# Pacing of the token-row scatter into the expert table on the GpSimd queue: completion waits replaced by memsets

A Trainium2 kernel in raw Bass, reviewed for correctness before it was run.

## The reference

~~~python
import numpy as np
import jax
import jax.numpy as jnp
def _softmax(x, axis=-1):
    return jax.nn.softmax(x, axis=axis)
def _gelu(x):
    return jax.nn.gelu(x, approximate=True)
def _silu(x):
    return jax.nn.silu(x)
def _sigmoid(x):
    return jax.nn.sigmoid(x)
def _layernorm(x, axis=-1, eps=1e-05):
    m = jnp.mean(x, axis=axis, keepdims=True)
    v = jnp.var(x, axis=axis, keepdims=True)
    return (x - m) / jnp.sqrt(v + eps)
def _scatter_add(tgt, idx, src, axis=0):
    return tgt.at[idx].add(src)
def _segment_sum(src, seg, n):
    return jax.ops.segment_sum(src, seg, n)
kernel_name = 'mk_flamingo_gated_d2_seqx_r8_934323'
def setup_inputs(seed: int=0):
    np.random.seed(seed)
    _w = jnp.asarray
    def _rec_inputs():
        import jax
        import jax.numpy as jnp
        _rk = jax.random.key(seed)
        x = 4.136e-05 + 0.9999 * jax.random.normal(jax.random.fold_in(_rk, 1), (4, 512, 128), jnp.float32)
        _lenS = 512 - jax.random.randint(jax.random.fold_in(_rk, 7), (4,), 0, max(1, 512 // 4) + 1, jnp.int32)
        _lenS2 = 77 - jax.random.randint(jax.random.fold_in(_rk, 8), (4,), 0, max(1, 77 // 4) + 1, jnp.int32)
        _ctx_1024P = jax.random.normal(jax.random.fold_in(_rk, 11), (4, 16, 128), jnp.float32)
        _ctx_1024c = jax.random.dirichlet(jax.random.fold_in(_rk, 511), 0.3 * jnp.ones((16,), jnp.float32), (4, 77))
        _ctx_1024t = jnp.einsum('bsk,bkd->bsd', _ctx_1024c, _ctx_1024P)
        _ctx_1024t = _ctx_1024t * jax.lax.rsqrt(jnp.mean(jnp.square(_ctx_1024t)) + 1e-12) * 0.953939
        ctx_1024 = -0.000125008 + 0.999885 * (_ctx_1024t + 0.3 * jax.random.normal(jax.random.fold_in(_rk, 611), (4, 77, 128), jnp.float32))
        _validS = jnp.arange(512)[None, :] < _lenS[:, None]
        _validS2 = jnp.arange(77)[None, :] < _lenS2[:, None]
        _causal = jnp.tril(jnp.ones((512, 512), dtype=bool))
        mask_1x1xSxS2_bk1 = jnp.broadcast_to(_validS2[0:1, None, None, :], (1, 1, 512, 77))
        _g = jax.random.normal(jax.random.fold_in(_rk, 9001), (2, 2), jnp.float32)
        _g = jnp.sign(_g) * jnp.maximum(jnp.abs(_g), 1.0) + (_g == 0) * 1.0
        g_xattn = _g[0]
        g_ffn = _g[1]
        return (x, ctx_1024, mask_1x1xSxS2_bk1, g_xattn, g_ffn)
    x, ctx_1024, mask_1x1xSxS2_bk1, g_xattn, g_ffn = _rec_inputs()
    def _L0_xattn_setup():
        import jax, jax.numpy as jnp
        import numpy as np
        B, TB, TH, D = (32, 128, 32, 128)
        key = jax.random.key(seed)
        kb, kh, kw = jax.random.split(key, 3)
        b = jax.random.normal(kb, (B, TB, D), dtype=jnp.float32)
        h = jax.random.normal(kh, (B, TH, D), dtype=jnp.float32)
        W_b = jax.random.normal(kw, (1, D, D), dtype=jnp.float32) * (1.0 / np.sqrt(D))
        return {'b': b, 'h': h, 'W_b': W_b}
    _L0_xattn_all = _L0_xattn_setup()
    _L0_xattn_in = {k: v for k, v in _L0_xattn_all.items() if k in ('W_b',)}
    del _L0_xattn_all
    def _L0_ffn_setup():
        import jax, jax.numpy as jnp
        import numpy as np
        QMAX = 127.0
        def _ste_round(v):
            return v + jax.lax.stop_gradient(jnp.round(v) - v)
        def _act_fake_quant(x, clip_factor):
            scale = jax.nn.sigmoid(clip_factor) * jnp.max(jnp.abs(x)) / QMAX
            return jnp.clip(_ste_round(x / scale), -QMAX - 1.0, QMAX) * scale
        def _weight_fake_quant(w):
            scale = jnp.max(jnp.abs(w), axis=1, keepdims=True) / QMAX
            return jnp.clip(_ste_round(w / scale), -QMAX - 1.0, QMAX) * scale
        key = jax.random.key(seed)
        k1, k2, k3, k4 = jax.random.split(key, 4)
        B, S, H, I = (8, 1024, 128, 352)
        return {'x': jax.random.normal(k1, (B, S, H), dtype=jnp.float32), 'clip_x': jnp.full((1,), 4.0, dtype=jnp.float32), 'clip_down': jnp.full((1,), 4.0, dtype=jnp.float32), 'w_gate': jax.random.normal(k2, (I, H), dtype=jnp.float32) * 0.02, 'w_up': jax.random.normal(k3, (I, H), dtype=jnp.float32) * 0.02, 'w_down': jax.random.normal(k4, (H, I), dtype=jnp.float32) * 0.02}
    _L0_ffn_all = _L0_ffn_setup()
    _L0_ffn_in = {k: v for k, v in _L0_ffn_all.items() if k in ('clip_x', 'clip_down', 'w_gate', 'w_up', 'w_down')}
    del _L0_ffn_all
    def _L1_xattn_setup():
        import jax, jax.numpy as jnp
        import numpy as np
        D_MODEL = 128
        NUM_HEADS = 16
        D_K = D_MODEL // NUM_HEADS
        def _split(x):
            B, S, _ = x.shape
            return x.reshape(B, S, NUM_HEADS, D_K).transpose(0, 2, 1, 3)
        key = jax.random.key(seed)
        ks = jax.random.split(key, 8)
        B, S = (2, 256)
        query = jax.random.normal(ks[0], (B, S, D_MODEL), dtype=jnp.float32)
        k_in = jax.random.normal(ks[1], (B, S, D_MODEL), dtype=jnp.float32)
        value = jax.random.normal(ks[2], (B, S, D_MODEL), dtype=jnp.float32)
        mask = jnp.triu(jnp.ones((S, S), dtype=bool), k=1)[None, None, :, :]
        scale = 1.0 / np.sqrt(D_MODEL)
        W_q = jax.random.normal(ks[3], (D_MODEL, D_MODEL), dtype=jnp.float32) * scale
        W_k = jax.random.normal(ks[4], (D_MODEL, D_MODEL), dtype=jnp.float32) * scale
        W_v = jax.random.normal(ks[5], (D_MODEL, D_MODEL), dtype=jnp.float32) * scale
        W_o = jax.random.normal(ks[6], (D_MODEL, D_MODEL), dtype=jnp.float32) * scale
        return {'query': query, 'key': k_in, 'value': value, 'mask': mask, 'W_q': W_q, 'W_k': W_k, 'W_v': W_v, 'W_o': W_o}
    _L1_xattn_all = _L1_xattn_setup()
    _L1_xattn_in = {k: v for k, v in _L1_xattn_all.items() if k in ('W_q', 'W_k', 'W_v', 'W_o')}
    del _L1_xattn_all
    def _L1_ffn_setup():
        import jax, jax.numpy as jnp
        import numpy as np
        TOP_K = 2
        key = jax.random.key(seed)
        k1, k2, k3, k4 = jax.random.split(key, 4)
        B, S, H, F, E = (2, 256, 128, 352, 8)
        hidden_states = jax.random.normal(k1, (B, S, H), dtype=jnp.float32)
        wqkv = jax.random.normal(k2, (3 * E, H), dtype=jnp.float32) * 0.02
        w1 = jax.random.normal(k3, (E, 2 * F, H), dtype=jnp.float32) * 0.02
        w2 = jax.random.normal(k4, (E, H, F), dtype=jnp.float32) * 0.02
        return {'hidden_states': hidden_states, 'wqkv': wqkv, 'w1': w1, 'w2': w2}
    _L1_ffn_all = _L1_ffn_setup()
    _L1_ffn_in = {k: v for k, v in _L1_ffn_all.items() if k in ('wqkv', 'w1', 'w2')}
    del _L1_ffn_all
    return {'x': x, 'ctx_1024': ctx_1024, 'mask_1x1xSxS2_bk1': mask_1x1xSxS2_bk1, 'g_xattn': g_xattn, 'g_ffn': g_ffn, 'L0_xattn_W_b': _L0_xattn_in['W_b'], 'L0_ffn_clip_x': _L0_ffn_in['clip_x'], 'L0_ffn_clip_down': _L0_ffn_in['clip_down'], 'L0_ffn_w_gate': _L0_ffn_in['w_gate'], 'L0_ffn_w_up': _L0_ffn_in['w_up'], 'L0_ffn_w_down': _L0_ffn_in['w_down'], 'L1_xattn_W_q': _L1_xattn_in['W_q'], 'L1_xattn_W_k': _L1_xattn_in['W_k'], 'L1_xattn_W_v': _L1_xattn_in['W_v'], 'L1_xattn_W_o': _L1_xattn_in['W_o'], 'L1_ffn_wqkv': _L1_ffn_in['wqkv'], 'L1_ffn_w1': _L1_ffn_in['w1'], 'L1_ffn_w2': _L1_ffn_in['w2']}
def reference(x, ctx_1024, mask_1x1xSxS2_bk1, g_xattn, g_ffn, L0_xattn_W_b, L0_ffn_clip_x, L0_ffn_clip_down, L0_ffn_w_gate, L0_ffn_w_up, L0_ffn_w_down, L1_xattn_W_q, L1_xattn_W_k, L1_xattn_W_v, L1_xattn_W_o, L1_ffn_wqkv, L1_ffn_w1, L1_ffn_w2):
    import jax
    import jax.numpy as jnp
    def _L0_xattn_ref(b, h, W_b):
        import jax, jax.numpy as jnp
        import numpy as np
        B, TB, TH, D = (32, 128, 32, 128)
        W = W_b[0]
        hW = jnp.einsum('bqd,de->bqe', h, W)
        scores = jnp.einsum('bqe,bke->bqk', hW, b)
        attn = jax.nn.softmax(scores, axis=-1)
        ctx = jnp.einsum('bqk,bkd->bqd', attn, b)
        return ctx
    def _L0_ffn_ref(x, clip_x, clip_down, w_gate, w_up, w_down):
        import jax, jax.numpy as jnp
        import numpy as np
        QMAX = 127.0
        def _ste_round(v):
            return v + jax.lax.stop_gradient(jnp.round(v) - v)
        def _act_fake_quant(x, clip_factor):
            scale = jax.nn.sigmoid(clip_factor) * jnp.max(jnp.abs(x)) / QMAX
            return jnp.clip(_ste_round(x / scale), -QMAX - 1.0, QMAX) * scale
        def _weight_fake_quant(w):
            scale = jnp.max(jnp.abs(w), axis=1, keepdims=True) / QMAX
            return jnp.clip(_ste_round(w / scale), -QMAX - 1.0, QMAX) * scale
        xq = _act_fake_quant(x, clip_x[0])
        gate = jnp.einsum('bsh,ih->bsi', xq, _weight_fake_quant(w_gate))
        up = jnp.einsum('bsh,ih->bsi', xq, _weight_fake_quant(w_up))
        h = _act_fake_quant(jax.nn.silu(gate) * up, clip_down[0])
        return jnp.einsum('bsi,hi->bsh', h, _weight_fake_quant(w_down))
    def _L1_xattn_ref(query, key, value, mask, W_q, W_k, W_v, W_o):
        import jax, jax.numpy as jnp
        import numpy as np
        D_MODEL = 128
        NUM_HEADS = 16
        D_K = D_MODEL // NUM_HEADS
        def _split(x):
            B, S, _ = x.shape
            return x.reshape(B, S, NUM_HEADS, D_K).transpose(0, 2, 1, 3)
        Q = _split(query @ W_q.T)
        K = _split(key @ W_k.T)
        V = _split(value @ W_v.T)
        scores = jnp.einsum('bhqd,bhkd->bhqk', Q, K) / jnp.sqrt(jnp.float32(D_K))
        scores = jnp.where(mask, -jnp.inf, scores)
        attn_w = jax.nn.softmax(scores, axis=-1)
        attn_w = jnp.nan_to_num(attn_w, nan=0.0)
        out = jnp.einsum('bhqk,bhkd->bhqd', attn_w, V)
        B, _, Sq, _ = out.shape
        merged = out.transpose(0, 2, 1, 3).reshape(B, Sq, D_MODEL)
        return merged @ W_o.T
    def _L1_ffn_ref(hidden_states, wqkv, w1, w2):
        import jax, jax.numpy as jnp
        import numpy as np
        TOP_K = 2
        b, s, h = hidden_states.shape
        E = w1.shape[0]
        mixed = hidden_states @ wqkv.T
        q, k, v = jnp.split(mixed, 3, axis=-1)
        q = q.astype(jnp.float32)
        k = k.astype(jnp.float32)
        v = v.astype(jnp.float32)
        attn = jax.nn.softmax(q[..., :, None] * k[..., None, :], axis=-1)
        logits = jnp.einsum('bsej,bsj->bse', attn, v).reshape(-1, E)
        top_logits, idx = jax.lax.top_k(logits, TOP_K)
        scores = jax.nn.softmax(top_logits.astype(jnp.float32), axis=-1).astype(hidden_states.dtype)
        N = b * s
        x = hidden_states.reshape(N, h)
        token_ids = jnp.repeat(jnp.arange(N), TOP_K)
        expert_ids = idx.reshape(-1)
        x_rep = x[token_ids]
        out = jnp.zeros_like(x_rep)
        for e in range(E):
            h1 = x_rep @ w1[e].T
            a, g = jnp.split(h1, 2, axis=-1)
            he = jax.nn.silu(a) * g @ w2[e].T
            out = out + jnp.where((expert_ids == e)[:, None], he, jnp.zeros((), out.dtype))
        out = out * scores.reshape(-1, 1)
        combined = out.reshape(N, TOP_K, h).sum(axis=1)
        return combined.reshape(b, s, h)
    x = x + jnp.tanh(g_xattn[0]) * _L0_xattn_ref(ctx_1024, _layernorm(x, axis=-1), L0_xattn_W_b)
    x = x + jnp.tanh(g_ffn[0]) * _L0_ffn_ref(_layernorm(x, axis=-1), L0_ffn_clip_x, L0_ffn_clip_down, L0_ffn_w_gate, L0_ffn_w_up, L0_ffn_w_down)
    x = x + jnp.tanh(g_xattn[1]) * _L1_xattn_ref(_layernorm(x, axis=-1), ctx_1024, ctx_1024, mask_1x1xSxS2_bk1, L1_xattn_W_q, L1_xattn_W_k, L1_xattn_W_v, L1_xattn_W_o)
    x = x + jnp.tanh(g_ffn[1]) * _L1_ffn_ref(_layernorm(x, axis=-1), L1_ffn_wqkv, L1_ffn_w1, L1_ffn_w2)
    return x
_drawn_inputs = setup_inputs
def setup_inputs(seed=0):
    import zlib
    import numpy as np
    out = dict(_drawn_inputs(seed))
    spreads = {'g_ffn': (-1.0, 0.6)}
    factors = {'L0_ffn_w_gate': 8.0,
     'L0_ffn_w_up': 8.0,
     'L0_ffn_w_down': 8.0,
     'L1_ffn_wqkv': 8.0,
     'L1_ffn_w1': 8.0,
     'L1_ffn_w2': 8.0}
    for name, (base, spread) in spreads.items():
        noise = np.random.default_rng([zlib.crc32(name.encode()), seed]).standard_normal(out[name].shape)
        drawn = base * np.exp(spread * noise) if base else spread * noise
        out[name] = jnp.asarray(drawn.astype(out[name].dtype))
    for name, factor in factors.items():
        out[name] = (out[name] * factor).astype(out[name].dtype)
    return out
~~~

## The kernel before

This version passed the check below.

Parts that the change does not touch are left out, as marked.

~~~python
from contextlib import ExitStack
import numpy as np
import concourse.bass as bass
from concourse import mybir
F32, BF16, I8, I32, U32, U8 = (mybir.dt.float32, mybir.dt.bfloat16, mybir.dt.int8, mybir.dt.int32,
                               mybir.dt.uint32, mybir.dt.uint8)
ALU = mybir.AluOpType
ACT = mybir.ActivationFunctionType
AX = mybir.AxisListType
P = 128
EPS = 1e-5
QMAX = 127.0
BIG = 1e30
FLOOR = -1e29
TINY = 1e-30
RSQRT_SEED = float(0x5F3759DF)
def flamingo_kernel(nc, x, ctx_rows, ctxT, mask, scal, wbT, w_gate, w_up, w_down,
                    wqT, wkT, wvT, woT, wqkvT, w1T, w2T, out):
    NB, S, D = x.shape
    KS = ctx_rows.shape[1]
    TB = S // P
    NT = NB * TB
    F = w_gate.shape[0]
    FC = [(c * P, min(P, F - c * P)) for c in range((F + P - 1) // P)]
    NF = len(FC)
    E = w1T.shape[0]
    H, DH = 16, 8
    HG = 32 // DH
    GC = HG * KS
    NG = H // HG
    HK = H * KS
    THIRD = (GC + 2) // 3
    HCH = [(g * GC + t * THIRD, min(THIRD, GC - t * THIRD)) for t in range(3) for g in range(NG)]
    HEADS = [(c0 // KS, (c0 + n - 1) // KS) for c0, n in HCH]
    NCH = len(HCH)
    HU = H // 2 * KS
    TOK = NB * S
    TILES_E = TOK // P
    NULL = E * TILES_E
    NTILE = (2 * TOK + E * (P - 1)) // P
    ROW = D + 16
    RING = 8
    XRING = 18
    SENT = (2, 4)
    WARM = 6
    FULL = [-((E * (P - 1) - 2 * S * (b + 1)) // P) for b in (1, 2)]
    PHASES = [(0, FULL[0]), (FULL[0], FULL[1]), (FULL[1], NTILE)]
    NPART = 3
    KM = NPART * H
    KROWS = KM + KS
    HS = S // 2
    TR = NCH // NG
    NOWHERE = 2 * TOK
    tbl = nc.dram_tensor("expert_rows", ((NULL + 1) * P, ROW), F32, kind="Internal").ap()
    planes = nc.dram_tensor("expert_out", (2 * TOK, D), F32, kind="Internal").ap()
    ctx = ExitStack()
    with ctx:
        def sb(name, shape, dt=F32):
            return ctx.enter_context(nc.sbuf_tensor(name, shape, dt))
        def sem(name):
            return ctx.enter_context(nc.semaphore(name))
        duo = ctx.enter_context(nc.psum_tensor("duo", [P, 2, 512], F32))
        bank = [ctx.enter_context(nc.psum_tensor(f"bank{i}", [P, 512], F32)) for i in range(2)] + [duo[:, 0, :], duo[:, 1, :]]
        wide = ctx.enter_context(nc.psum_tensor("wide", [P, 4, 512], F32))
# ... lines 65 to 93 left out
        NH = NB * NF * S
# ... lines 95 to 115 left out
        LAP = NF * P - F
# ... lines 117 to 127 left out
        slot = sb("slot", [P, 2, NT], I32)
        blank = sb("blank", [P, 3, ROW])
        cntf = sb("cntf", [1, E]); cnti = sb("cnti", [1, E], I32); tls = sb("tls", [1, E]); tend = sb("tend", [1, E])
        begin = sb("begin", [1, E + 1]); taken = sb("taken", [1, E]); upto = sb("upto", [1, E + 1]); gain = sb("gain", [1, E])
# ... lines 132 to 158 left out
            sem(n) for n in ("am_ready", "amT_psum", "amr_ready", "amb_psum", "qscale_ready"))
        h8_ready, hb_ready, gu_psum, sil_ready, hid_ready = (
            sem(n) for n in ("h8_ready", "hb_ready", "gu_psum", "sil_ready", "hid_ready"))
        hid8_ready, hidb_ready, dn_psum, dn_ready = sem("hid8_ready"), sem("hidb_ready"), sem("dn_psum"), sem("dn_ready")
        q_psum, q_ready = sem("q_psum"), sem("q_ready")
        sC_psum, max_ready, split_ready, comb_psum, combT_ready, mneg_copied, pick_made = (
            sem(n) for n in ("sC_psum", "max_ready", "split_ready", "comb_psum", "combT_ready", "mneg_copied", "pick_made"))
        sT_psum, pT_ready, pv_psum, e_gate = sem("sT_psum"), sem("pT_ready"), sem("pv_psum"), sem("e_gate")
        ln_ready, rE_ready, oT_ready, wo_psum, xC_ready = (
            sem(n) for n in ("ln_ready", "rE_ready", "oT_ready", "wo_psum", "xC_ready"))
        mix_psum, qkm_ready, qke_ready, gd_ready, ge_ready, ohs_ready, rank_psum, slot_ready = (
            sem(n) for n in ("mix_psum", "qkm_ready", "qke_ready", "gd_ready", "ge_ready", "ohs_ready", "rank_psum", "slot_ready"))
        pay2_ready, mix_read, rank_read = sem("pay2_ready"), sem("mix_read"), sem("rank_read")
        blank_ready, tbl_blank, rows_sent = sem("blank_ready"), sem("tbl_blank"), [sem("rows_sent0"), sem("rows_sent1")]
        turns_ready = sem("turns_ready")
        e_load = [sem(f"e_load{i}") for i in range(XRING)]
        e_scat = [sem(f"e_scat{i}") for i in range(XRING)]
        e_hT_psum, e_hT, e_w1, e_sil, e_hid, e_w2, e_y = (
            sem(n) for n in ("e_hT_psum", "e_hT", "e_w1", "e_sil", "e_hid", "e_w2", "e_y"))
        lap_zero = sem("lap_zero")
        w1_load = [sem(f"w1_load{i}") for i in range(RING)]
        y_load = [sem("y_load0"), sem("y_load1")]
        out_ready, out_sent = sem("out_ready"), sem("out_sent")
        x_v = x.rearrange("b (p j) d -> b p j d", p=P)
        out_v = out.rearrange("b (p j) d -> b p j d", p=P)
        pl_v = planes.rearrange("(k b p j) d -> k b p j d", k=2, b=NB, p=P)
        tbl_v = tbl.rearrange("(p n r) c -> p n (r c)", p=P, r=3)
        quads = [("max", 0, j) for j in range(TB)]
        for b in range(NB):
            for t in range(TR):
                quads.append(("exp", b, t))
                if b + 1 < NB and t < 2:
                    quads += [("max", b + 1, 2 * t), ("max", b + 1, 2 * t + 1)]
        quad_no = {q: n for n, q in enumerate(quads)}
        pairs = [wide[:, 0:2, :], wide[:, 2:4, :], duo[:]]
        def pair(kind, b, k, i):
            return pairs[(2 * quad_no[kind, b, k] + i) % 3]
        def emptied(place):
            kind, b, k = quads[place // 2]
            if kind == "max":
                return max_ready, 2 * (TB * b + k) + place % 2 + 1
            return pT_ready, NG * (TR * b + k) + 2 * (place % 2 + 1)
        def obank(b, half):
            return bank[2] if b == NB - 1 and half else bank[1][:]
        def sbank(b):
            return wide[:, 3, :] if b % 2 else bank[1][:]
        rsqrt_turns = [NB + b for b in range(NB - 1)] + list(range(2 * NB, 3 * NB + 2)) + [4 * NB - 1]
        def keys(t):
            return slice(THIRD * t, THIRD * t + HCH[NG * t][1])
        def xb(b):
            return xs[:, b * TB:(b + 1) * TB, :]
        block = ctx.enter_context(nc.Block())
        @block.sync
        def _(sp):
            for b in range(NB):
                sp.dma_start(xb(b), x_v[b]).then_inc(ld_x[b], 16)
            for w, k in ((w_gate, 0), (w_up, NF)):
                sp.dma_start(wgu[:, k:k + 2, :], w[0:2 * P, :].rearrange("(c p) d -> p c d", p=P)).then_inc(ld_wb, 16)
                sp.dma_start(wgu[0:FC[-1][1], k + 2, :], w[2 * P:F, :]).then_inc(ld_wb, 16)
            sp.dma_start(wd[:], w_down).then_inc(ld_wb, 16)
            for t, w in ((wqT_s, wqT), (wkT_s, wkT), (wvT_s, wvT), (woT_s, woT), (wqkv_s, wqkvT)):
                sp.dma_start(t[:], w).then_inc(ld_wc, 16)
            sp.dma_start(msk[:], mask.rearrange("(p j) k -> p j k", p=P)).then_inc(ld_wc, 16)
            sp.wait_ge(va_ready, 1)
            sp.wait_ge(vblk_zero, 1)
            for c, (c0, n) in enumerate(HCH):
                for hd in range(HEADS[c][0], HEADS[c][1] + 1):
                    a, z = max(c0, hd * KS), min(c0 + n, (hd + 1) * KS)
                    l = hd % HG
                    sp.dma_start(vblk[a - c0:z - c0, c, :, l * DH:(l + 1) * DH],
                                 va[a - hd * KS:z - hd * KS, :, hd * DH:(hd + 1) * DH]).then_inc(vblk_ready, 16)
            w2v = w2_s[:].rearrange("p (e c d) -> p e c d", e=E, c=NF)
            for c, (f0, n) in enumerate(FC):
                sp.dma_start(w2v[P - n:P, :, c, :], w2T[:, f0:f0 + n, :].rearrange("e f d -> f e d")).then_inc(ld_exp, 16)
            def numbers(of, i, n, most):
                _, vs = nc.values_load_multi_w_load_instructions(
                    of[0:1, bass.ds(i, n)], engines=[mybir.EngineType.SP], min_val=0, max_val=most,
                    skip_runtime_bounds_check_because="the vector engine takes the minimum with the last one before it stores them")
                return vs
            def load_w1(i, e):
                if i >= RING:
                    sp.wait_ge(e_w1, i - RING + 1)
                sp.dma_start(w1r[:, i % RING, :], w1T[bass.ds(e, 1), :, :].rearrange("e d f -> d (e f)")).then_inc(w1_load[i % RING], 16)
            def load_x(i, r):
                if i >= XRING:
                    sp.wait_ge(e_scat[i % XRING], 16 * (i // XRING))
                sp.dma_start(mpay[:, i % XRING, :], tbl[bass.ds(r, P), :]).then_inc(e_load[i % XRING], 16)
            for k, (first, end) in enumerate(PHASES):
                sp.wait_ge(turns_ready, k + 1)
                for g in range(first, end, RING):
                    n = min(RING, end - g)
                    es, rs = numbers(expi, g, n, E - 1), numbers(rowi, g, n, NULL * P)
                    ahead = 4 if g == first else 0
                    for m in range(ahead):
                        load_w1(g + m, es[m])
                    if g == first:
                        if k == 0:
                            sp.wait_ge(pv_psum, 2 * (NB - 1))
                            sp.wait_ge(rows_sent[0], 32 * TB)
                            sp.wait_ge(rows_sent[1], 32 * TB)
                        else:
                            sp.wait_ge(rows_sent[(k + 1) % 2], 64 * TB)
                    for m in range(n):
                        if m >= ahead:
                            load_w1(g + m, es[m])
                        load_x(g + m, rs[m])
            for j in range(XRING):
                sp.wait_ge(e_scat[j], 16 * len(range(j, NTILE, XRING)))
            for b in range(NB):
                if b >= 2:
                    sp.wait_ge(out_ready, b - 1)
                for k in range(2):
                    sp.dma_start(yb[:, b % 2, :, k, :], pl_v[k, b]).then_inc(y_load[b % 2], 16)
            for b in range(NB):
                sp.wait_ge(out_ready, b + 1)
                sp.dma_start(out_v[b], xb(b)).then_inc(out_sent, 16)
            sp.wait_ge(out_sent, 16 * NB)
        @block.gpsimd
        def _(pool):
            n_chain = [0]
            def link(ins):
                n_chain[0] += 1
                ins.then_inc(pool_chain, 1)
                pool.wait_ge(pool_chain, n_chain[0])
            link(pool.memset(ident[:], 0.0))
            link(pool.affine_select(out=ident[:], in_=ident[:], compare_op=ALU.not_equal, fill=1.0, base=0,
                                    pattern=[[-1, P]], channel_multiplier=1))
            pool.tensor_copy(identb[:], ident[:]).then_inc(ident_made, 1)
            pool.wait_ge(ident_made, 1)
            pool.memset(wgu[FC[-1][1]:, NF - 1::NF, :], 1.0).then_inc(pads_made, 1)
            pool.wait_ge(pads_made, 1)
            pool.memset(onesf[:], 1.0).then_inc(consts_made, 1)
            pool.wait_ge(consts_made, 1)
            link(pool.affine_select(out=before[:], in_=onesf[:], compare_op=ALU.is_gt, fill=0.0, base=0,
                                    pattern=[[1, P]], channel_multiplier=-1))
            for t, p_, c_, n_ in ((headof, 1, -DH, H),):
                link(pool.memset(t[:], 1.0))
                link(pool.affine_select(out=t[:], in_=t[:], compare_op=ALU.is_ge, fill=0.0, base=0,
                                        pattern=[[c_, n_]], channel_multiplier=p_))
                link(pool.affine_select(out=t[:], in_=t[:], compare_op=ALU.is_ge, fill=0.0, base=DH - 1,
                                        pattern=[[-c_, n_]], channel_multiplier=-p_))
            link(pool.memset(tiny[:], TINY))
            pool.memset(onesb[:], 1.0).then_inc(consts_made, 1)
            pool.wait_ge(consts_made, 2)
            pool.iota(iota8[:], [[0, TB], [1, E]], base=0, channel_multiplier=0, allow_small_or_imprecise_dtypes=True)
            pool.iota(region[:], [[0, TB], [TILES_E * P, E]], base=0, channel_multiplier=0,
                      allow_small_or_imprecise_dtypes=True)
            pool.iota(tokid[:], [[TOK, 2], [S, NB], [1, TB]], base=0, channel_multiplier=TB)
            link(pool.memset(hones[:], 1.0))
            hv = hones[:].rearrange("p t (l d) -> p t l d", l=HG)
            link(pool.affine_select(out=hv, in_=hv, compare_op=ALU.is_ge, fill=0.0, base=0,
                                    pattern=[[THIRD, TR], [-KS, HG], [0, DH]], channel_multiplier=1))
            link(pool.affine_select(out=hv, in_=hv, compare_op=ALU.is_ge, fill=0.0, base=KS - 1,
                                    pattern=[[-THIRD, TR], [KS, HG], [0, DH]], channel_multiplier=-1))
            def rsqrt(n):
                turn_ = rsqrt_turns.index(n) + 1
                pool.wait_ge(stats_ready, turn_)
                y, v, t = rstd[:, n, :], rvp[:], rtp[:]
                link(pool.tensor_scalar(v, mv[:, n, :, 1], EPS, None, ALU.add))
                link(pool.tensor_scalar(y.bitcast(I32), v.bitcast(I32), -0.5, RSQRT_SEED, ALU.mult, ALU.add))
                for k in range(3):
                    link(pool.tensor_tensor(t, y, y, ALU.mult))
                    link(pool.tensor_tensor(t, t, v, ALU.mult))
                    link(pool.tensor_scalar(t, t, -0.5, 1.5, ALU.mult, ALU.add))
                    ins = pool.tensor_tensor(y, y, t, ALU.mult)
                    if k < 2:
                        link(ins)
                ins.then_inc(rstd_ready, 1)
                pool.wait_ge(rstd_ready, turn_)
            for n in rsqrt_turns[0:NB - 1]:
                rsqrt(n)
            pool.wait_ge(gu_psum, 1)
            link(pool.tensor_tensor(partof[:], ident[:, 0:H], ident[:, H:2 * H], ALU.add))
            link(pool.tensor_tensor(partof[:], partof[:], ident[:, 2 * H:KM], ALU.add))
            pool.tensor_tensor(pick[:], partof[:, :, None].broadcast_to([P, H, KS]),
                               ident[:, None, KM:KROWS].broadcast_to([P, H, KS]), ALU.add).then_inc(pick_made, 1)
            link(pool.memset(blank[:], 0.0))
            link(pool.memset(blank[:, :, D:D + 1].bitcast(I32), NOWHERE))
            for k in range(3):
                n = ((NULL + 1) // 3 + 2) // 3
                a, z = k * n, min((k + 1) * n, (NULL + 1) // 3)
                pool.dma_start(tbl_v[:, a:z, :], blank[:].rearrange("p r c -> p (r c)")[:, None, :]
                               .broadcast_to([P, z - a, 3 * ROW])).then_inc(tbl_blank, 16)
            pool.iota(begin[:], [[TILES_E, E + 1]], base=0, channel_multiplier=0, allow_small_or_imprecise_dtypes=True)
            pool.memset(taken[:], 0.0)
            pool.memset(upto[:], 0.0)
            pool.iota(turn[:], [[1, NTILE], [0, E]], base=0, channel_multiplier=0, allow_small_or_imprecise_dtypes=True)
            pool.memset(pay[:], 0.0)
            pool.memset(prior[:, 0, :], 0.0).then_inc(consts_made, 1)
            pool.wait_ge(mneg_ready, 1)
            for k in range(2):
                pool.tensor_copy(comb[:, k, :, KM:KROWS], mneg[:]).then_inc(mneg_copied, 1)
            for n in rsqrt_turns[NB - 1:-1]:
                rsqrt(n)
            def send(b):
                pool.wait_ge(slot_ready, b + 1)
                pool.wait_ge(pay2_ready, b + 1)
                for j in range(TB):
                    for k in range(2):
                        t = b * TB + j
                        if 2 * j + k:
                            pool.wait_ge(rows_sent[b % 2], 32 * TB * (b // 2) + 16 * (2 * j + k))
                        pool.indirect_dma_start(tbl, bass.IndirectOffsetOnAxis(ap=slot[:, k, t:t + 1], axis=0),
                                                pay[:, b % 2, k, j, :], None).then_inc(rows_sent[b % 2], 16)
            pool.wait_ge(tbl_blank, 48)
            for b in range(2):
                send(b)
            last_row = pool.to_reg(NOWHERE - 1)
            def scatter(i):
                pool.wait_ge(e_y, i + 1)
                pool.indirect_dma_start(planes, bass.IndirectOffsetOnAxis(ap=mpay[:, i % XRING, D:D + 1].bitcast(I32), axis=0),
                                        my[:, i % XRING, :], None, bounds_check=last_row, oob_is_err=False).then_inc(e_scat[i % XRING], 16)
            rsqrt(rsqrt_turns[-1])
            for i in range(SENT[0]):
                scatter(i)
            send(2)
            for i in range(SENT[0], SENT[1]):
                scatter(i)
            send(3)
            for i in range(SENT[1], NTILE):
                scatter(i)
        @block.scalar
        def _(act):
            def copy_hT(n, dst):
                act.wait_ge(hT_psum, n + 1)
                act.activation(dst, bank[0][:], ACT.Copy).then_inc(hT_ready, 1)
            act.dma_start(wbT_s[:], wbT).then_inc(ld_ctx, 16)
            act.dma_start(ctxT_s[:], ctxT).then_inc(ld_ctx, 16)
            act.dma_start(scl[:], scal[None, :].broadcast_to([P, 6])).then_inc(ld_scal, 16)
            act.dma_start(ctxr[:], ctx_rows.rearrange("b k d -> k b d")).then_inc(ld_ctxr, 16)
            act.wait_ge(ident_made, 1)
            act.activation(vblk[:].rearrange("p c b d -> p c (b d)"), ident[:, None, :].broadcast_to([P, NCH, P]), ACT.Copy,
                           scale=0.0).then_inc(vblk_zero, 1)
            act.activation(w2_s[0:LAP, :].rearrange("p (e c d) -> p e c d", e=E, c=NF)[:, :, NF - 1, :],
                           ident[0:LAP, None, :].broadcast_to([LAP, E, P]), ACT.Copy, scale=0.0).then_inc(lap_zero, 1)
            act.wait_ge(ld_scal, 16)
            act.activation(th[:, 0:4], scl[:, 0:4], ACT.Tanh).then_inc(act_chain, 1)
            act.activation(th[:, 4:6], scl[:, 4:6], ACT.Tanh, scale=0.5).then_inc(gates_ready, 1)
            act.wait_ge(mA_psum, 1)
            act.activation(mA[:], wide[:, 1, 0:NB * KS], ACT.Copy).then_inc(mA_ready, 1)
            def A0(b):
                if b >= 2:
                    act.wait_ge(sA_psum, b - 1)
                copy_hT(b, hT[:, b % 2, :])
            def A1(b):
                act.wait_ge(nmA_ready, b + 1)
                for j in range(TB):
                    ins = act.activation(pA[:, b, j, :], sbank(b)[:, j * KS:(j + 1) * KS], ACT.Exp, bias=nmA[:, b, j:j + 1])
                ins.then_inc(pA_ready, 1)
            def A2(b):
                act.wait_ge(pTA_psum, b + 1)
                if b >= 2:
                    act.wait_ge(oA_psum, b - 1)
                act.activation(pTA[:, b % 2, :], bank[2][0:KS, :], ACT.Copy).then_inc(pTA_ready, 1)
            def weights_B():
                act.wait_ge(wq8_ready, 1)
                act.activation(wqb[:], wq8[:], ACT.Copy)
                act.activation(wdb[:], wd8[:], ACT.Copy).then_inc(wq_ready, 1)
                act.wait_ge(wT_psum, 1)
                act.wait_ge(wdrow_psum, 1)
                act.activation(wguT[:].rearrange("p c f -> p (c f)"), wide[:, 1, :].bitcast(BF16)[:, 0:2 * NF * P], ACT.Copy)
                for c, (_, n) in enumerate(FC):
                    act.activation(wdT[0:n, c, :], wide[0:n, 2, :].bitcast(BF16)[:, c * P:(c + 1) * P], ACT.Copy)
                act.activation(wdrow[:], wide[:, 2, 2 * P:3 * P], ACT.Copy).then_inc(wT_ready, 1)
            def weights_C():
                act.wait_ge(kv_psum, 1)
                act.wait_ge(hsel_ready, 1)
                for l in range(HG):
                    ins = act.activation(kblk[:, :, l * KS:(l + 1) * KS], wide[:, 1, 0:NB * KS].rearrange("p (b k) -> p b k", b=NB),
                                         ACT.Copy, scale=headsel[:, l:l + 1])
                ins.then_inc(kT_ready, 1)
                act.wait_ge(kv_psum, 2)
                act.activation(va[:], wide[0:KS, 3, :].rearrange("p (b d) -> p b d", b=NB), ACT.Copy).then_inc(va_ready, 1)
            A0(0)
            A0(1)
            A1(0)
            A0(2)
            A2(0)
            A1(1)
            A0(3)
            A2(1)
            A1(2)
            A1(3)
            weights_B()
            A2(2)
            copy_hT(NB, h2T[:, 0, :])
            A2(3)
            copy_hT(NB + 1, h2T[:, 1, :])
            weights_C()
            for b in range(2, NB):
                copy_hT(NB + b, h2T[:, b, :])
            for b in range(NB):
                act.wait_ge(h8_ready, b + 1)
                act.activation(hb[:, b, :], h8[:, b, :], ACT.Copy).then_inc(hb_ready, 1)
            for u in range(NB * NF):
                c, n = u % NF, FC[u % NF][1]
                act.wait_ge(gu_psum, u + 1)
                if u >= 2:
                    act.wait_ge(hid_ready, u - 1)
                act.activation(sil[0:n, u % 2, :], wide[0:n, 2 * (u % 2), :], ACT.Silu, scale=gus[0:n, c:c + 1]).then_inc(sil_ready, 1)
            for b in range(NB):
                act.wait_ge(hid8_ready, b + 1)
                for c, (_, n) in enumerate(FC):
                    act.activation(hidb[0:n, b, c, :], hid8[0:n, b, c, :], ACT.Copy).then_inc(hidb_ready, 1)
            def copy_q(b):
                act.wait_ge(q_psum, b + 1)
                act.activation(qT[:, b, :], bank[1][:], ACT.Copy).then_inc(q_ready, 1)
            for b in range(NB):
                copy_hT(2 * NB + b, hT[:, b % 2, :])
                copy_q(b)
            def copy_comb(b):
                act.wait_ge(comb_psum, b + 1)
                act.activation(combT[0:KROWS, b % 2, :], bank[0][:].bitcast(BF16)[0:KROWS, 0:S], ACT.Copy).then_inc(combT_ready, 1)
            def expT(b, t, pair_no):
                if pair_no == 0:
                    act.wait_ge(sT_psum, TR * b + t + 1)
                    if b == 0 and t == 0:
                        act.wait_ge(dn_psum, NB)
                    if b >= 2 and t == 0:
                        act.wait_ge(pv_psum, 2 * (b - 1))
                for i in range(2):
                    c = NG * t + 2 * pair_no + i
                    w = HCH[c][1]
                    act.activation(pT[0:w, (NCH * b + c) % (2 * NCH), :], pair("exp", b, t, pair_no)[0:w, i, :], ACT.Exp,
                                   scale=float(DH) ** -0.5).then_inc(pT_ready, 1)
            def recip(b, half):
                n = 2 * b + half
                act.wait_ge(pv_psum, n + 1)
                if n >= 2:
                    act.wait_ge(oT_ready, n - 1)
                act.activation(lnS[:, n % 2, :], obank(b, half)[:, HS:S], ACT.Ln, bias=tiny[:]).then_inc(ln_ready, 1)
                act.wait_ge(ln_ready, n + 1)
                act.activation(rE[:, n % 2, :], lnS[:, n % 2, :], ACT.Exp, scale=-1.0).then_inc(rE_ready, 1)
            def router(b, step):
                if step == 0:
                    copy_hT(3 * NB + b, hT[:, b % 2, :])
                    act.wait_ge(h_ready, 3 * NB + b + 1)
                    if b >= 2:
                        act.wait_ge(rows_sent[b % 2], 32 * TB * (b // 2))
                    act.activation(pay[:, b % 2, 1, :, 0:D], pay[:, b % 2, 0, :, 0:D], ACT.Copy).then_inc(pay2_ready, 1)
                if step == 1:
                    act.wait_ge(qkm_ready, b + 1)
                    act.activation(qk[:], qk[:], ACT.Exp).then_inc(qke_ready, 1)
                if step == 2:
                    act.wait_ge(gd_ready, b + 1)
                    act.activation(ge[:], gd[:], ACT.Exp).then_inc(ge_ready, 1)
            act.add_instruction(mybir.InstLoadActFuncSet(name=nc.get_next_instruction_name(), act_func_set_id=6, ins=[], outs=[],
                                                         engine=mybir.EngineType.Activation))
            copy_comb(0)
            for b in range(NB):
                for i in range(2):
                    expT(b, 0, i)
                if b >= 2:
                    router(b - 2, 1)
                if b >= 1:
                    recip(b - 1, 0)
                if 1 <= b < NB - 1:
                    recip(b - 1, 1)
                for i in range(2):
                    expT(b, 1, i)
                if b == NB - 1:
                    recip(b - 1, 1)
                if b >= 2:
                    router(b - 2, 2)
                expT(b, 2, 0)
                if b + 1 < NB:
                    copy_comb(b + 1)
                expT(b, 2, 1)
                if 1 <= b < NB - 1:
                    router(b - 1, 0)
            recip(NB - 1, 0)
            router(NB - 2, 0)
            recip(NB - 1, 1)
            act.add_instruction(mybir.InstLoadActFuncSet(name=nc.get_next_instruction_name(), act_func_set_id=0, ins=[], outs=[],
                                                         engine=mybir.EngineType.Activation))
            router(NB - 2, 1)
            def e_copy_hT(i):
                act.wait_ge(e_hT_psum, i + 1)
                if i >= 2:
                    act.wait_ge(e_w1, i - 1)
                act.activation(mhT[:, i % 2, :], bank[3][:, 0:P], ACT.Copy).then_inc(e_hT, 1)
            def e_tanh(i):
                act.wait_ge(e_gate, i + 1)
                if i >= 2:
                    act.wait_ge(e_hid, i - 1)
                act.activation(mth[:, i % 2], wide[:, 2 * (i % 2), 0:NF * P].rearrange("p (c t) -> p c t", c=NF),
                               ACT.Tanh, scale=0.5).then_inc(e_sil, 1)
            def e_scale(i):
                act.wait_ge(e_w2, i + 1)
                if i >= XRING:
                    act.wait_ge(e_scat[i % XRING], 16 * (i // XRING))
                act.activation(my[:, i % XRING, :], bank[1 + i % 2][:, 0:D], ACT.Copy,
                               scale=mpay[:, i % XRING, D + 1:D + 2]).then_inc(e_y, 1)
            def first(i):
                e_copy_hT(i)
                e_copy_hT(i + 1)
            def tile(i, end):
                if i + 2 < end:
                    e_copy_hT(i + 2)
                if i + 1 < end:
                    e_tanh(i + 1)
                e_scale(i)
                if i == 2:
                    router(NB - 1, 0)
                if i == 4:
# ... lines 564 to 900 left out
        def _(dve):
# ... lines 902 to 1131 left out
            def router(b, step, half=None):
                pb = pay[:, b % 2]
                if step == 0:
                    if b >= 2:
                        dve.wait_ge(rows_sent[b % 2], 32 * TB * (b // 2))
                    normalise(3 * NB + b, pb[:, 0, :, 0:D])
                if step == 1 and half in (None, 0):
# ... lines 1139 to 1288 left out
def kernel(**inputs):
# ... lines 1290 to 1310 left out
    args = [nc.dram_tensor(f"in_{n}", a.shape, _mybir.dt.from_np(a.dtype), kind="ExternalInput").ap() for n, a in arrays.items()]
    out = nc.dram_tensor("out_0", (4, 512, 128), _mybir.dt.float32, kind="ExternalOutput").ap()
# ... lines 1313 to 1316 left out
~~~

## The change

`send(b)` scatters a batch's token rows into the DRAM table `expert_rows` with eight indirect DMAs. The version before waited for each DMA to complete before issuing the next. Now the eight are issued without those round trips, with a short GpSimd memset of the spent `blank` buffer between neighbours as spacing. Consumers still wait for the whole batch's total on `rows_sent`.

~~~diff
--- before.py
+++ after.py
@@ -355,12 +355,12 @@
                 pool.wait_ge(pay2_ready, b + 1)
                 for j in range(TB):
                     for k in range(2):
                         t = b * TB + j
-                        if 2 * j + k:
-                            pool.wait_ge(rows_sent[b % 2], 32 * TB * (b // 2) + 16 * (2 * j + k))
                         pool.indirect_dma_start(tbl, bass.IndirectOffsetOnAxis(ap=slot[:, k, t:t + 1], axis=0),
                                                 pay[:, b % 2, k, j, :], None).then_inc(rows_sent[b % 2], 16)
+                        if 2 * j + k < 2 * TB - 1:
+                            pool.memset(blank[:], 0.0)
             pool.wait_ge(tbl_blank, 48)
             for b in range(2):
                 send(b)
             last_row = pool.to_reg(NOWHERE - 1)
~~~

## The check

The check is the build for the chip, then a run in the instruction-level simulator with its race detector on. The run must end, and the outputs must be finite and agree with the reference within bounds. The ways it can end:

A. it passes
B. a data race: two accesses to the same memory (SBUF, PSUM or DRAM) that nothing orders, a PSUM bank conflict among them
C. a semaphore race: a wait that different increments can meet, or an increment or clear that is not ordered with a wait and can change what the wait sees
D. deadlock or hang: instructions wait on each other for ever, whether the build finds the cycle, the simulator stops, or the run times out
E. NaN or inf turns up in an output or on the way
F. wrong values: finite, but they differ from the reference by more than the check allows
G. a read of memory that was never written or still holds another tile's data, or an access out of bounds
H. the build refuses the kernel: no space, an operand or instruction that the hardware rules do not allow, or a check of the builder such as low-precision accumulation
I. the chip stops the program with an error

## The review, before the run

**Semaphore counts.** TB = 4, so `send(b)` issues 8 DMAs of 16 on `rows_sent[b % 2]`, 128 per batch.
- The remaining visible waits ask only for whole batches. SP uses `32 * TB` = 128 on both semaphores before phase 0, then `64 * TB` = 256. ACT and DVE use `32 * TB * (b // 2)`, which is 128 for b = 2 and 3.
- 128 is reached only when all eight DMAs have landed, whatever their order. The removed waits were the only visible ones at an intermediate value.
- Batch 2's increments cannot mix with batch 0's. `send(2)` waits `pay2_ready` ≥ 3, and ACT's `router(2, 0)` raises that only after `rows_sent[0]` ≥ 128. Batch 3 against batch 1 is the same.
- Several DMAs on one semaphore with a wait for the total already occur: `tbl_blank` (three, waited at 48, also on this queue) and the two `y_load` copies per batch.

**DRAM `tbl`.** The eight scatters may now be in flight together.
- Each (token, k) has its own slot, so their rows are disjoint.
- The passing version already overlapped such accesses. The last DMA of `send(0)` and the first of `send(1)` use different semaphores, and no visible wait on `rows_sent` stands between them.
- Phase 0 loads of `tbl[bass.ds(r, P)]` are not ordered with all of `send(2)`. Consecutive `scatter(i)` into `planes` also have no wait on each other. The detector must therefore be going by real rows.
- Blanking finishes first: `pool.wait_ge(tbl_blank, 48)`.

**Sources `pay` and `slot`.**
- `pay[:, b % 2]` is rewritten for b + 2 by DVE (`normalise`) and by ACT (the copy into plane 1). Both wait for 128.
- `slot[:, k, t:t + 1]` has its own column for each t.

**Table readers.** Phase 0 needs both semaphores at 128. Phases 1 and 2 need 256 on semaphore 0 and then on semaphore 1. These waits still cover every row a tile needs.

**Queue capacity.** The blanking DMAs already put 128 × 43 = 5504 runs in flight on this queue. Eight scatters of 128 rows are fewer.

**Deadlock.** Only waits were removed and no increment was lost. The GpSimd stream gets 7 short memsets per send.

**The new writes to `blank`.** Its only visible readers are the three `tbl_blank` DMAs, complete before `send(0)`. Erasing the NOWHERE column afterwards does no harm. Shape, dtype and engine match the earlier memset.

**Least trusted place.** The seven `pool.memset(blank[:], 0.0)` calls per send are same-engine writes to the same bytes with no `link` between them.
- Elsewhere the GpSimd code links dependent steps, including the earlier pair of `blank` memsets, which was also write-after-write.
- A detector that demands a semaphore for every same-engine conflict would report this pair.
- Against that, the Trainium skill's GPSIMD reference says each core owns fixed partitions and takes instructions in sequence. The hazard it describes is reading what another core wrote. Here every core rewrites zeros over its own partitions and nobody reads them.
- The kernel already relies on in-order GpSimd completion: `taken`, `upto` and `pay` are covered only by the later `consts_made` increment and other later increments on that queue.
- No line closes this fully, so a race report is the main alternative.

**Numerics and NaN.** The table contents are the same, and no tile reads a row before its batch total.

Chances: A 0.51, B 0.36, C 0.05, D 0.02, E 0.01, F 0.02, G 0.01, H 0.01, I 0.01.

Forecast: A

## The result

The version failed with a data race.

~~~text
RaceCondition: Single-core race (core 0)
WRITE(blank) without proper synchronization with prior op WRITE(blank) which is Pool instruction #166, but this WRITE is only synchronized with Pool instructions through #164.
Prior Instruction I-1075 :  PL Memset out=[dt.float32@blank_set:[[432, 128], [1, 432]]] mode=Const constant=0 
Current Instruction I-1079 :  PL Memset out=[dt.float32@blank_set:[[432, 128], [1, 432]]] mode=Const constant=0 
~~~

## The repair

A later version passed the same check. Against the failing version:

~~~diff
--- before.py
+++ after.py
@@ -353,19 +353,19 @@
             def send(b):
                 pool.wait_ge(slot_ready, b + 1)
                 pool.wait_ge(pay2_ready, b + 1)
                 for j in range(TB):
                     for k in range(2):
                         t = b * TB + j
                         pool.indirect_dma_start(tbl, bass.IndirectOffsetOnAxis(ap=slot[:, k, t:t + 1], axis=0),
                                                 pay[:, b % 2, k, j, :], None).then_inc(rows_sent[b % 2], 16)
                         if 2 * j + k < 2 * TB - 1:
-                            pool.memset(blank[:], 0.0)
+                            link(pool.memset(blank[:], 0.0))
             pool.wait_ge(tbl_blank, 48)
             for b in range(2):
                 send(b)
             last_row = pool.to_reg(NOWHERE - 1)
             def scatter(i):
                 pool.wait_ge(e_y, i + 1)
                 pool.indirect_dma_start(planes, bass.IndirectOffsetOnAxis(ap=mpay[:, i % XRING, D:D + 1].bitcast(I32), axis=0),
                                         my[:, i % XRING, :], None, bounds_check=last_row, oob_is_err=False).then_inc(e_scat[i % XRING], 16)
             rsqrt(rsqrt_turns[-1])
~~~

## Why

The fault is the added line `pool.memset(blank[:], 0.0)` in `send(b)`. It writes all of `blank` seven times per call, carries no `then_inc`, and no wait on its completion stands before the next one in the same call. Within one `send`, each added memset after the first therefore overwrites bytes that the one before it wrote, and no semaphore orders the two writes.

The tool message fits this line. Both instructions are Pool memsets of constant 0 over `[[432, 128], [1, 432]]`. `blank` is `[P, 3, ROW]` with `ROW = D + 16` = 144, so one partition holds 3 × 144 = 432 elements. Both writes cover the whole buffer.

The order of events in the code is as follows.

1. The two early writes of `blank`, `link(pool.memset(blank[:], 0.0))` and the `NOWHERE` memset, are both linked. The three DMAs that read `blank` are waited on by `pool.wait_ge(tbl_blank, 48)`.
2. The last GpSimd compute instruction before `send(0)` ends `rsqrt`. It increments `rstd_ready`, and the queue waits for that.
3. In `send(0)` at j = 0, k = 0, a DMA is issued and the first added memset follows. Its earlier conflicts are all covered by step 1, so it is clean.
4. At j = 0, k = 1, a second DMA and a second memset follow. Nothing waits for the first memset, so the pair is unordered.

The message says the current write is synchronised only through #164 and that the prior write is #166. That fits #164 as the end of `rsqrt`, #165 as the first indirect DMA and #166 as the first added memset. This reading assumes that a DMA takes a number. The absolute numbers are not derived here, because a plain count of the GpSimd block comes out five lower.

The increment on `rows_sent` belongs to the DMA, not to the memset. No wait on it remains inside `send`, so it orders nothing between two memsets.

The repair changes one line to `link(pool.memset(blank[:], 0.0))`. `link` adds one to `pool_chain` when the memset completes and makes the GpSimd queue wait for the running count `n_chain[0]`. Every later memset, in the same `send` or the next, then starts after the earlier one has finished. This is a real ordering, so it removes the race rather than hiding it.

The removed wait, `pool.wait_ge(rows_sent[b % 2], 32 * TB * (b // 2) + 16 * (2 * j + k))`, is not the reported fault. The repaired version still lacks it and passed. Eight scatters that may be in flight together on one semaphore, with waits for batch totals in the lines shown, were therefore acceptable to this check. The `slot`, `pay` and `tbl` accesses have nothing to do with the message.

The evidence does not settle whether the memsets are useful as spacing. Deleting them altogether would also remove the conflicting writes (not run).

## On a chip

Probably only the checker objects. The Trainium skill's GPSIMD reference says each core serves its own fixed 16 partitions and goes to the next instruction when its share of the last is done, and here each core would write the same zeros over its own partitions, with no reader in the lines shown after `tbl_blank` reaches 48. No chip run is shown.

## The review in hindsight

The review found the exact place and cause, the "same-engine writes to the same bytes with no `link` between them", and gave B 0.36, but it forecast A.

Two steps tipped it. The first was the argument that "every core rewrites zeros over its own partitions and nobody reads them". That bears on harm on the chip, while the check was a race detector, which reported the pair although both memsets write the constant 0.

The second was "The kernel already relies on in-order GpSimd completion: `taken`, `upto` and `pay` are covered only by the later `consts_made` increment". That precedent shows at most a later increment on the same queue standing for earlier instructions. Those memsets write different buffers and do not conflict with each other, and within one `send` the only increments between the added memsets are those of the DMAs, with no wait on them.

The closer precedent was in the review itself: the earlier pair of `blank` memsets is write after write on one engine, and the first is linked before the second. The `ident`, `headof` and `hones` sequences follow the same pattern. The review also wrote "No line closes this fully", which left its forecast of a pass without the line it needed. Its reading of the removed `rows_sent` waits as safe is borne out by the repaired run, as far as this check goes.

## What to carry to other kernels

When an instruction is added in a loop, check its output against its own previous trip, even if nobody reads the buffer. The race detector reported two GpSimd memsets of the same constant to the same bytes because no semaphore ordered them, so queue order and equal values did not satisfy it. If a later increment on the same queue is meant to cover an earlier compute instruction that the queue has not waited for, check that it belongs to an engine instruction and not to a DMA, and that both it and a wait on it stand between the two conflicting accesses. Keep the question of harm on the chip apart from the question of what the check demands.
